# A change to a kernel

A Trainium2 kernel in Tile for eight cores. Each change is traced through the code before it is run; then its result is given, and at the end why.

## The inputs

From the reference program:

~~~python
kernel_name = 'mk_macaron_d1_jaxref_r8_3c3bdf'
~~~

The reference program's inputs, by name, type and shape, before any split over the cores:

~~~text
L0_attn_x: bfloat16 [1, 1024, 256]
L0_attn_Wq: bfloat16 [256, 256]
L0_attn_bq: bfloat16 [256]
L0_attn_Wk: bfloat16 [256, 64]
L0_attn_bk: bfloat16 [64]
L0_attn_Wv: bfloat16 [256, 64]
L0_attn_bv: bfloat16 [64]
L0_attn_Wo: bfloat16 [256, 256]
L0_attn_bo: bfloat16 [256]
L0_ffn_gate_w: bfloat16 [16, 256]
L0_ffn_sgate_w: bfloat16 [1, 256]
L0_ffn_w13: bfloat16 [16, 352, 256]
L0_ffn_w2: bfloat16 [16, 256, 176]
L0_ffn_shared_gate_up_w: bfloat16 [1408, 256]
L0_ffn_shared_down_w: bfloat16 [256, 704]
~~~

## The kernel

This version passes the check below.

~~~python
import numpy as np
import concourse.bass as bass
from concourse import mybir
from concourse.kernels.custom_comms.mesh import (
    tile_mesh_allgather_device,
    tile_mesh_alltoall_device,
    tile_mesh_einops_device,
)
F32, BF, I32 = mybir.dt.float32, mybir.dt.bfloat16, mybir.dt.int32
AF, ALU, AX = mybir.ActivationFunctionType, mybir.AluOpType, mybir.AxisListType
GROUPS = [list(range(8))]
CORES = ("core_a", "core_b", "hbm")
EPS = 1e-5
NI = 440
KI = 110
Z_MIN, Z_MAX = 1e-20, 1e30
def input_shard_spec():
    return {
        "L0_ffn_w13": (CORES, None, None),
        "L0_ffn_w2": (CORES, None, None),
        "L0_ffn_shared_down_w": (None, CORES),
    }
def _core_table():
    tab = np.zeros((8, 128, 80), np.float32)
    p = np.arange(128)
    upper = p >= 64
    ab = (p % 32) // 16
    inv = 1.0 / 10000.0 ** (np.arange(0, 8, 2, dtype=np.float32) / 8)
    for c in range(8):
        pos = np.where(upper, 64 * (15 - c) + p - 64, 64 * c + p).astype(np.float32)
        f = np.outer(pos, inv.astype(np.float32))
        tab[c, :, 0:8] = np.repeat(np.cos(f), 2, axis=1)
        s = np.repeat(np.sin(f), 2, axis=1)
        s[:, 0::2] *= -1
        tab[c, :, 8:16] = s
        for i in range(1, 8):
            m = float(c + i < 8)
            k = i - 1
            tab[c, :, 16 + k] = np.where(ab == 0, 1 - m, m)
            tab[c, :, 23 + k] = np.where(ab == 1, m, 0)
            tab[c, :, 30 + k] = np.where(ab == 1, 1 - m, 0)
            tab[c, :, 37 + k] = m
            tab[c, :, 44 + k] = np.where(upper, 1 - m, 0)
            tab[c, :, 51 + k] = np.where(upper, 0, 1 - m)
            tab[c, :, 58 + k] = np.where(upper, 1, m)
            tab[c, :, 65 + k] = np.where(upper, 0, 1 - m)
        tab[c, :, 72] = ab == 0
        tab[c, :, 73] = ab == 1
    return tab
def _safe_table():
    t = np.zeros((8, 128, 3, 9, 128), np.float32)
    q = np.arange(128)[:, None] % 64
    key = np.arange(128)[None, :]
    row_ab = np.arange(128) % 32 // 16
    for c in range(8):
        for i in range(9):
            first_b = c + i < 8
            for ab in range(2):
                if i == 0:
                    ok = (key < 64) | (key - 64 <= q) if ab else np.zeros((128, 128), bool)
                elif i == 8:
                    ok = (key <= q) & (key < 64) if ab == 0 else np.zeros((128, 128), bool)
                else:
                    mine = np.where(key < 64, first_b, True) == bool(ab)
                    ok = np.broadcast_to(mine, (128, 128))
                t[c, :, ab, i] = np.where(ok, 0.0, -1e30)
            kab = 1 if i == 0 else 0 if i == 8 else np.where(np.arange(128) < 64, int(first_b), 1)
            t[c, :, 2, i] = np.where(row_ab[:, None] == kab, -1.0, 0.0)
    return t
def _static_table():
    t = np.zeros((128, 392), np.float32)
    p = np.arange(128)
    t[:, 0:128] = np.eye(128)
    q = np.arange(64)
    t[:, 128:192] = (p[:, None] % 64) == q[None]
    t[:, 192:256] = np.where((p[:, None] < 64) | ((p[:, None] - 64) <= q[None]), 0.0, -1e30)
    t[:, 256:320] = np.where(p[:, None] % 64 <= q[None], 0.0, -1e30)
    for ab in range(2):
        for j in range(4):
            for d in range(9):
                t[32 * j + 16 * (1 - ab) + d, 320 + 36 * ab + 9 * j + d] = 1.0
    return t
def kernel(tc, ins, outs):
    nc = tc.nc
    import ml_dtypes
    ins = {k: v.ap() if hasattr(v, "ap") and callable(v.ap) else v[:] for k, v in ins.items()}
    core_tab = nc.inline_tensor(_core_table(), name="core_tab")
    stat_tab = nc.inline_tensor(_static_table().astype(ml_dtypes.bfloat16), name="stat_tab")
    safe_tab = nc.inline_tensor(_safe_table().astype(ml_dtypes.bfloat16), name="safe_tab")
    x_in = ins["L0_attn_x"][0]
    out = outs[0][0]
    mm, tr = nc.tensor.matmul, nc.tensor.transpose
    act, V = nc.scalar.activation, nc.vector
    from contextlib import ExitStack
    with ExitStack() as es:
        cp = es.enter_context(tc.sbuf_pool(name="consts", bufs=1))
        wk = es.enter_context(tc.sbuf_pool(name="work", bufs=3))
        stat = cp.tile([128, 392], BF, name="stat")
        xin = cp.tile([128, 8, 256], BF, name="xin")
        w13n = cp.tile([88, 8, 256], BF, name="w13n")
        shn = cp.tile([88, 2, 256], BF, name="shn")
        w2n = cp.tile([128, 2, NI], BF, name="w2n")
        gn = cp.tile([19, 256], BF, name="gn")
        tab = cp.tile([128, 80], F32, name="tab")
        xown = cp.tile([128, 256], BF, name="xown")
        wqkv = cp.tile([128, 2, 704], BF, name="wqkv")
        bqkv = cp.tile([1, 704], BF, name="bqkv")
        wo = cp.tile([128, 2, 256], BF, name="wo")
        bo = cp.tile([1, 256], BF, name="bo")
        ones = cp.tile([1, 128], BF, name="ones")
        ET = mybir.EngineType
        w13 = ins["L0_ffn_w13"].flatten_outer_dims()
        w2 = ins["L0_ffn_w2"]
        shw = ins["L0_ffn_shared_gate_up_w"]
        ld = tc.manual_schedule(engines={ET.SP, ET.PE, ET.Activation, ET.DVE})
        es.enter_context(ld)
        nc.sync.dma_start(out=xin[:, 0:4], in_=x_in[0:512].rearrange("(p b) h -> p b h", b=4))
        nc.scalar.dma_start(out=xin[:, 4:8], in_=x_in[512:1024].rearrange("(p b) h -> p b h", b=4))
        nc.sync.dma_start(out=stat[:], in_=stat_tab[:])
        nc.scalar.dma_start(out=w13n[:], in_=w13.rearrange("(q p) h -> p q h", p=88))
        nc.sync.dma_start(out=gn[0:16], in_=ins["L0_ffn_gate_w"][:])
        nc.sync.dma_start(out=gn[18:19], in_=ins["L0_ffn_sgate_w"][:])
        for e in range(2):
            nc.sync.dma_start(
                out=w2n[:, :, e * 176 : (e + 1) * 176],
                in_=w2[e].rearrange("(k p) i -> p k i", p=128),
            )
        nc.sync.dma_start(
            out=w2n[:, :, 352:440],
            in_=ins["L0_ffn_shared_down_w"].rearrange("(k p) i -> p k i", p=128),
        )
        pid = nc.gpsimd.partition_id()
        nc.gpsimd.dma_start(out=gn[16:18], in_=ins["L0_ffn_gate_w"][bass.ds(pid * 2, 2)])
        nc.gpsimd.dma_start(out=shn[:], in_=shw.rearrange("(t r) h -> r t h", t=2)[bass.ds(pid * 88, 88)])
        nc.gpsimd.dma_start(out=tab[:], in_=core_tab[bass.ds(pid, 1)].rearrange("o p f -> (o p) f"))
        nc.gpsimd.dma_start(out=xown[0:64], in_=x_in[bass.ds(pid * 64, 64)])
        nc.gpsimd.dma_start(out=xown[64:128], in_=x_in[bass.ds(960 - pid * 64, 64)])
        nc.sync.dma_start(out=wqkv[:, :, 192:448], in_=ins["L0_attn_Wq"].rearrange("(k p) n -> p k n", p=128))
        nc.sync.dma_start(out=wqkv[:, :, 0:64], in_=ins["L0_attn_Wk"].rearrange("(k p) n -> p k n", p=128))
        nc.sync.dma_start(out=wqkv[:, :, 64:128], in_=ins["L0_attn_Wv"].rearrange("(k p) n -> p k n", p=128))
        nc.sync.dma_start(out=bqkv[:, 192:448], in_=ins["L0_attn_bq"].unsqueeze(0))
        nc.sync.dma_start(out=bqkv[:, 0:64], in_=ins["L0_attn_bk"].unsqueeze(0))
        nc.sync.dma_start(out=bqkv[:, 64:128], in_=ins["L0_attn_bv"].unsqueeze(0))
        nc.sync.dma_start(out=wo[:], in_=ins["L0_attn_Wo"].rearrange("(k p) n -> p k n", p=128))
        nc.sync.dma_start(out=bo[:], in_=ins["L0_attn_bo"].unsqueeze(0))
        for o in range(2):
            for dst, a, n in ((128, 0, 64), (448, 192, 256)):
                nc.gpsimd.tensor_copy(
                    wqkv[:, :, dst + o : dst + n : 2], wqkv[:, :, a + 1 - o : a + n : 2]
                )
                nc.gpsimd.tensor_copy(bqkv[:, dst + o : dst + n : 2], bqkv[:, a + 1 - o : a + n : 2])
        ident = stat[:, 0:128]
        istack = stat[:, 128:192]
        zer = cp.tile([128, 512], BF, name="zer")
        V.memset(zer[:], 0.0)
        V.memset(ones[:], 1.0)
        onec = cp.tile([128, 1], BF, name="onec")
        V.memset(onec[:], 1.0)
        epsb = cp.tile([128, 1], F32, name="epsb")
        V.memset(epsb[:], EPS)
        w2T = cp.tile([128, 4, 256], BF, name="w2T")
        V.memset(w2T[96:128], 0.0)
        qpad = cp.tile([128, 8, 4, 2, 2, 8], BF, name="qpad")
        V.memset(qpad[:], 0.0)
        vst = cp.tile([128, 9, 8, 32], BF, name="vst")
        V.memset(vst[:], 0.0)
        WT = cp.tile([128, 2, 2 * NI], BF, name="WT")
        gT = cp.tile([128, 2, 19], BF, name="gT")
        WTall = cp.tile([128, 8, 2, 2 * NI], BF, name="WTall")
        w2Tall = cp.tile([128, 8, 4, 256], BF, name="w2Tall")
        xnT = cp.tile([128, 8, 2, 128], BF, name="xnT")
        part = cp.tile([128, 8, 256], BF, name="part")
        got = cp.tile([128, 8, 256], BF, name="got")
        LNEXP = lambda: nc.scalar.preload_act_table_set("natural_log_exp_and_others")
        SILU = lambda: nc.scalar.preload_act_table_set("silu_and_others")
        def rsqrt(var, dst, n):
            l = wk.tile([128, n], F32, tag="l%d" % n, name="l")
            act(l[:], var, AF.Ln, bias=epsb[:])
            act(dst, l[:], AF.Exp, scale=-0.5)
        def router(lg, n, own, coef_e, coef_s):
            ne = own[1] - own[0]
            ncol = max(16, own[1])
            shp = lambda c, nm: wk.tile([128, n, c], F32, tag="%s%d" % (nm, n), name=nm)
            top, ls, th = shp(8, "top"), shp(18, "ls"), shp(19, "th")
            for t in range(n):
                V.max(top[:, t], lg[:, t, 0:16])
            act(th[:, :, 18:19], lg[:, :, ncol : ncol + 1], AF.Tanh, scale=0.5)
            yield
            V.tensor_tensor(
                ls[:, :, 0:ncol], top[:, :, 0:1].to_broadcast([128, n, ncol]), lg[:, :, 0:ncol], ALU.subtract
            )
            act(th[:, :, 0:ncol], ls[:, :, 0:ncol], AF.Tanh, scale=0.5)
            mk = shp(ne, "mk")
            V.tensor_tensor(
                mk[:], lg[:, :, own[0] : own[1]], top[:, :, 3:4].to_broadcast([128, n, ne]), ALU.is_ge
            )
            V.tensor_scalar(coef_s, th[:, :, 18:19], 0.25, 0.25, ALU.mult, ALU.add)
            yield
            V.tensor_scalar(th[:, :, 0:ncol], th[:, :, 0:ncol], 1.0, None, ALU.add)
            yield
            rc, sm, rs = shp(18, "rc"), shp(1, "sm"), shp(1, "rs")
            V.reciprocal(rc[:, :, 0:ncol], th[:, :, 0:ncol])
            yield
            V.tensor_reduce(sm[:], rc[:, :, 0:16], AX.X, ALU.add)
            V.scalar_tensor_tensor(mk[:], rc[:, :, own[0] : own[1]], 0.5, mk[:], ALU.subtract, ALU.mult)
            yield
            V.tensor_scalar(sm[:], sm[:], 2.0, -16.0, ALU.mult, ALU.add)
            yield
            V.reciprocal(rs[:], sm[:])
            yield
            V.tensor_tensor(coef_e, mk[:], rs[:].to_broadcast([128, n, ne]), ALU.mult)
        def weave(steps, fill=()):
            fill = list(fill)
            for _ in steps:
                if fill:
                    fill.pop(0)()
            for f in fill:
                f()
        def ffn_gu(ps, xT, wt):
            g = ps.tile([128, NI], F32, tag="g", name="g", bufs=2)
            u = ps.tile([128, NI], F32, tag="u", name="u", bufs=2)
            for k in range(2):
                mm(g[:], lhsT=xT[k], rhs=wt[:, k, 0:NI], start=k == 0, stop=k == 1)
            for k in range(2):
                mm(u[:], lhsT=xT[k], rhs=wt[:, k, NI : 2 * NI], start=k == 0, stop=k == 1)
            sg = wk.tile([128, NI], F32, tag="sg", name="sg")
            act(sg[:], g[:], AF.Silu)
            return sg, u
        def ffn_tr(ps, gu, coefs, tick, reverse):
            sg, u = gu
            h = wk.tile([128, NI], BF, tag="h", name="h")
            for (a, b), cf in zip(((0, 176), (176, 352), (352, 440)), coefs):
                V.scalar_tensor_tensor(h[:, a:b], sg[:, a:b], cf, u[:, a:b], ALU.mult, ALU.mult)
                tick()
            hp = ps.tile([128, 4, 128], BF, tag="hp", name="hp", bufs=2)
            for k in range(4):
                tr(hp[0:KI, k], h[:, k * KI : (k + 1) * KI], ident)
            hT = wk.tile([KI, 4, 128], BF, tag="hT", name="hT")
            src = hp[0:KI]
            if reverse:
                nc.scalar.copy(
                    hT[:].rearrange("i k (d a) -> i k d a", d=8), src.rearrange("i k (d a) -> i k d a", d=8)[:, :, ::-1]
                )
            else:
                nc.scalar.copy(hT[:], src)
            return hT
        def ffn_down(hT, w2t, out_ps, start, stop):
            for k in range(4):
                mm(out_ps, lhsT=hT[:, k], rhs=w2t[0:KI, k], start=start and k == 0, stop=stop and k == 3)
        def ffn(ps, n, xT, wt, w2t, coefs, out_ps, start, stop, done, tick=lambda: None, at=lambda t: None, reverse=lambda t: False):
            gus, hTs = {}, {}
            gus[0] = ffn_gu(ps, xT(0), wt(0))
            for t in range(n + 1):
                if t + 1 < n:
                    gus[t + 1] = ffn_gu(ps, xT(t + 1), wt(t + 1))
                at(t)
                if t == n - 1:
                    hTs[t] = ffn_tr(ps, gus.pop(t), coefs(t), tick, reverse(t))
                if t >= 1:
                    o = out_ps(t - 1)
                    ffn_down(hTs.pop(t - 1), w2t(t - 1), o, start(t - 1), stop(t - 1))
                    done(t - 1, o)
                    tick()
                if t < n - 1:
                    hTs[t] = ffn_tr(ps, gus.pop(t), coefs(t), tick, reverse(t))
        with tc.psum_pool(name="psA", bufs=1) as ps:
            LNEXP()
            mv = cp.tile([128, 8, 2], F32, name="mv")
            rstd = cp.tile([128, 8], F32, name="rstd")
            lg = ps.tile([128, 8, 19], F32, tag="lg", name="lg", bufs=1)
            state = {"wrm": ps.tile([128, 512], F32, tag="g", name="wrm", bufs=2)}
            def warm(n, w=512):
                for i in range(n):
                    mm(state["wrm"][:, 0:w], lhsT=zer[:, 0:128], rhs=zer[:, 0:w], start=True, stop=True)
            warm(12)
            coef = cp.tile([128, 8, 3], F32, name="coef")
            sts, xns = {}, {}
            def stats(t):
                sts[t] = wk.tile([128, 6], F32, tag="st8", name="st8", bufs=8)
                V.bn_stats(sts[t][:], xin[:, t])
            def norm(t):
                xns[t] = wk.tile([128, 256], BF, tag="xn", name="xn", bufs=8)
                V.tensor_scalar(xns[t][:], xin[:, t], mv[:, t, 0:1], rstd[:, t : t + 1], ALU.subtract, ALU.mult)
            def ln_tr(t, copy=None):
                xp = ps.tile([128, 2, 128], BF, tag="hp", name="xp", bufs=2)
                for k in range(2):
                    tr(xp[:, k], xns[t][:, k * 128 : (k + 1) * 128], ident)
                (copy or nc.scalar.copy)(xnT[:, t], xp[:])
            def logits(t):
                for k in range(2):
                    mm(lg[:, t], lhsT=xnT[:, t, k], rhs=gT[:, k], start=k == 0, stop=k == 1)
            blocks = [w13n[:, 0], w13n[:, 1], w13n[:, 4], w13n[:, 5], shn[:, 0]]
            blocks += [w13n[:, 2], w13n[:, 3], w13n[:, 6], w13n[:, 7], shn[:, 1]]
            gp = ps.tile([128, 2, 20], BF, tag="out", name="gp", bufs=1)
            for k in range(2):
                tr(gp[:, k, 0:19], gn[:, k * 128 : (k + 1) * 128], ident[0:19, 0:19])
            for b in range(2):
                for t in range(4 * b, 4 * b + 4):
                    stats(t)
                for t in range(4 * b, 4 * b + 4):
                    V.bn_aggr(mv[:, t], sts[t][:])
                rsqrt(mv[:, 4 * b : 4 * b + 4, 1], rstd[:, 4 * b : 4 * b + 4], 4)
                if b == 0:
                    nc.scalar.copy(gT[:], gp[:, :, 0:19])
            SILU()
            for t in range(4):
                norm(t)
            wps = [ps.tile([128, 2 * NI], BF, tag="u", name="wp", bufs=2) for k in range(2)]
            def wtr(k, which):
                for i in which:
                    tr(wps[k][:, i * 88 : (i + 1) * 88], blocks[i][:, k * 128 : (k + 1) * 128], ident[0:88, 0:88])
            own, sh = (0, 1, 2, 3, 5, 6, 7, 8), (4, 9)
            wtr(0, own)
            ln_tr(0, V.tensor_copy)
            ln_tr(1, V.tensor_copy)
            wtr(1, own)
            ln_tr(2, V.tensor_copy)
            ln_tr(3, V.tensor_copy)
            for k in range(2):
                wtr(k, sh)
            nc.scalar.copy(WT[:, 0], wps[0][:])
            V.tensor_copy(WT[:, 1], wps[1][:])
            for t in range(4):
                logits(t)
            w2p = ps.tile([KI, 4, 256], BF, tag="out", name="w2p", bufs=1)
            for hh in range(2):
                for k in range(4):
                    tr(w2p[:, k, hh * 128 : (hh + 1) * 128], w2n[:, hh, k * KI : (k + 1) * KI], ident)
            tile_mesh_allgather_device(tc, WTall[:], WT[:], "R p k f -> S p R k f", replica_groups=GROUPS)
            weave(
                router(lg[:, 0:4], 4, (16, 18), coef[:, 0:4, 0:2], coef[:, 0:4, 2:3]),
                [lambda t=t: norm(t) for t in range(4, 8)],
            )
            state["bg"] = iter(())
            def tick():
                next(state["bg"], None)
            def at(t):
                if t == 0:
                    for x in range(4, 8):
                        ln_tr(x)
                    nc.scalar.copy(w2T[0:KI], w2p[:])
                    for x in range(4, 8):
                        logits(x)
                if t == 1:
                    state["bg"] = router(lg[:, 4:8], 4, (16, 18), coef[:, 4:8, 0:2], coef[:, 4:8, 2:3])
                if t == 4:
                    for _ in state["bg"]:
                        pass
            def a2a(hf):
                tile_mesh_alltoall_device(
                    tc, got[64 * hf : 64 * hf + 64], part[:, 4 * hf : 4 * hf + 4], "R (S a) b c -> S (a b) R c",
                    sizes={"S": 8, "a": 16, "b": 4}, replica_groups=GROUPS,
                )
            def part_out(t, o):
                if t == 7:
                    V.tensor_copy(part[:, t], o)
                else:
                    nc.scalar.copy(part[:, t], o)
                if t == 3:
                    a2a(0)
            ffn(
                ps, 8, lambda t: [xnT[:, t, k] for k in range(2)], lambda t: WT, lambda t: w2T,
                lambda t: [coef[:, t, i : i + 1] for i in range(3)],
                lambda t: ps.tile([128, 256], F32, tag="lg" if t == 7 else "out", name="op", bufs=1)[:],
                lambda t: True, lambda t: True, part_out, tick, at, lambda t: t >= 4,
            )
            a2a(1)
            LNEXP()
            state["wrm"] = ps.tile([128, 512], F32, tag="g", name="wrm2", bufs=2)
            warm(3)
            V.memset(vst[:, 0, :, 8], 1.0)
            V.memset(vst[:, 8, :, 24], 1.0)
            for i in range(1, 8):
                V.tensor_copy(vst[:, i, :, 8], tab[:, 57 + i : 58 + i].to_broadcast([128, 8]))
                V.tensor_copy(vst[:, i, :, 24], tab[:, 64 + i : 65 + i].to_broadcast([128, 8]))
        def layernorm(x, dst, nm, pool=cp):
            st = wk.tile([128, 6], F32, tag="st", name="st")
            V.bn_stats(st[:], x)
            m = pool.tile([128, 2], F32, name=nm + "mv")
            V.bn_aggr(m[:], st[:])
            l = pool.tile([128, 1], F32, name=nm + "l")
            rsqrt(m[:, 1:2], l[:], 1)
            V.tensor_scalar(dst, x, m[:, 0:1], l[:], ALU.subtract, ALU.mult)
        def finish(ps, pool, acc, safe=False):
            nS = 1 if safe else 3
            oT = pool.tile([128, 512], BF, name="oT")
            nc.scalar.copy(oT[:, 0:256], acc[0][:, 0:256])
            V.tensor_copy(oT[:, 256:512], acc[1][:, 0:256])
            yo = ps.tile([128, 1024], F32, tag="S", name="yo", bufs=nS)[:, 0:256]
            mm(yo, lhsT=ones[:], rhs=bo[:], start=True, stop=False)
            for k in range(2):
                mm(yo, lhsT=ident, rhs=x1h[:, k], start=False, stop=False)
            ot = ps.tile([128, 8, 4, 9], F32, tag="S" if not safe else "ot", name="ot", bufs=nS)
            for sh in range(8):
                for ab in range(2):
                    mm(
                        ot[64 * ab : 64 * ab + 64, sh].rearrange("p j d -> p (j d)"),
                        lhsT=oT[:, sh * 64 : (sh + 1) * 64], rhs=stat[:, 320 + 36 * ab : 356 + 36 * ab],
                        start=True, stop=True, skip_group_check=True,
                    )
            rz = pool.tile([128, 8, 4, 1], F32, name="rz")
            V.reciprocal(rz[:], ot[:, :, :, 8:9])
            zz = None if safe else pool.tile([128, 8, 4], F32, name="zz")
            on = pool.tile([128, 4, 2, 4, 8], BF, name="on")
            for s in range(2):
                V.tensor_tensor(
                    on[:, :, s].rearrange("p j h d -> p h j d"), ot[:, s * 4 : s * 4 + 4, :, 0:8],
                    rz[:, s * 4 : s * 4 + 4].to_broadcast([128, 4, 4, 8]), ALU.mult,
                )
            if not safe:
                state["wrm"] = ps.tile([128, 512], F32, tag="S", name="wrm5", bufs=nS, padded_shape=[128, 1024])
                warm(2)
            onf = on[:].rearrange("p j s h d -> p (j s h d)")
            onT = pool.tile([128, 2, 128], BF, name="onT")
            op = ps.tile([128, 2, 128], BF, tag="misc", name="onp", bufs=2)
            for k in range(2):
                tr(op[:, k], onf[:, k * 128 : (k + 1) * 128], ident)
            V.tensor_copy(onT[:], op[:])
            if not safe:
                tile_mesh_allgather_device(tc, w2Tall[:], w2T[:], "R p k f -> S p R k f", replica_groups=GROUPS)
                nc.gpsimd.dma_start(
                    out=stab[:], in_=safe_tab[bass.ds(pid, 1)].rearrange("o p a i k -> (o p) a i k")
                )
            if not safe:
                warm(1)
            for k in range(2):
                mm(yo, lhsT=onT[:, k], rhs=wo[:, k], start=False, stop=k == 1)
            xn3 = pool.tile([128, 256], BF, name="xn3")
            if not safe:
                warm(4)
            layernorm(yo, xn3[:], "n3", pool)
            SILU()
            if not safe:
                nc.scalar.copy(zz[:], ot[:, :, :, 8])
            nc.scalar.copy(x2[:], yo)
            xp = ps.tile([128, 2, 128], BF, tag="misc", name="xp3", bufs=2)
            for k in range(2):
                tr(xp[:, k], xn3[:, k * 128 : (k + 1) * 128], ident)
            if not safe:
                warm(1)
            xT3 = pool.tile([128, 2, 128], BF, name="xT3")
            V.tensor_copy(xT3[:], xp[:])
            return xT3, zz
        x2 = cp.tile([128, 256], F32, name="x2")
        x1h = cp.tile([128, 2, 256], BF, name="x1h")
        stab = cp.tile([128, 3, 9, 128], BF, name="stab")
        kvs = cp.tile([128, 256], BF, name="kvs")
        kva = cp.tile([128, 8 * 256], BF, name="kva")
        with tc.psum_pool(name="psB", bufs=1) as ps:
            Ss = {}
            def bias(i, jj):
                Ss[i, jj] = ps.tile([128, 2, 512], F32, tag="S", name="S", bufs=3)
                bias_mm(i, jj)
            def bias_mm(i, jj):
                S = Ss[i, jj]
                if i in (0, 8):
                    b = stat[:, 192:256] if i == 0 else stat[:, 256:320]
                    for x in range(2):
                        mm(
                            S[:, x], lhsT=ident, rhs=b.unsqueeze(1).to_broadcast([128, 8, 64]),
                            start=True, stop=False, skip_group_check=True,
                        )
            rs = ps.tile([128, 256], F32, tag="misc", name="rs", bufs=2)
            mm(rs[:], lhsT=ident, rhs=xown[:], start=True, stop=False, skip_group_check=True)
            for hf in range(2):
                H = slice(64 * hf, 64 * hf + 64)
                for r in range(8):
                    mm(rs[H], lhsT=ident[H, H], rhs=got[H, r], start=False, stop=r == 7, skip_group_check=True)
            bias(0, 0)
            bias(0, 1)
            bias_mm(0, 0)
            xn2 = cp.tile([128, 256], BF, name="xn2")
            layernorm(rs[:], xn2[:], "n2")
            xp = ps.tile([128, 2, 128], BF, tag="misc", name="xp", bufs=2)
            for k in range(2):
                tr(xp[:, k], xn2[:, k * 128 : (k + 1) * 128], ident)
            bias_mm(0, 1)
            qq = ps.tile([128, 1024], F32, tag="S", name="qq", bufs=3)[:, 0:512]
            mm(qq, lhsT=ones[:], rhs=bqkv[:, 192:704], start=True, stop=False)
            xT2 = cp.tile([128, 2, 128], BF, name="xT2")
            nc.scalar.copy(xT2[:], xp[:])
            x1f = cp.tile([128, 256], F32, name="x1f")
            nc.scalar.copy(x1f[:], rs[:])
            xTaa = cp.tile([128, 2, 2, 64], BF, name="xTaa")
            V.tensor_copy(xTaa[:], xp[:, :, 0:64].unsqueeze(2).to_broadcast([128, 2, 2, 64]))
            for k in range(2):
                mm(qq, lhsT=xT2[:, k], rhs=wqkv[:, k, 192:704], start=False, stop=k == 1)
            kv = ps.tile([128, 512], F32, tag="misc", name="kv", bufs=2)
            mm(kv[:, 0:192], lhsT=ones[:], rhs=bqkv[:, 0:192], start=True, stop=False, skip_group_check=True)
            mm(kv[:, 192:256], lhsT=ones[:], rhs=bqkv[:, 64:128], start=False, stop=False, skip_group_check=True)
            for k in range(2):
                mm(kv[:, 0:192], lhsT=xT2[:, k], rhs=wqkv[:, k, 0:192], start=False, stop=k == 1, skip_group_check=True)
            for k in range(2):
                l = xTaa[:, k].rearrange("p a b -> p (a b)")
                mm(kv[:, 192:256], lhsT=l, rhs=wqkv[:, k, 64:128], start=False, stop=k == 1, skip_group_check=True)
            bias_mm(0, 1)
            bias_mm(0, 1)
            cos, sin = tab[:, 0:8], tab[:, 8:16]
            def rope(x, xr, n, nm):
                t1 = cp.tile([128, n, 8], F32, name=nm + "1")
                t2 = cp.tile([128, n, 8], F32, name=nm + "2")
                for t, v, w in ((t1, x, cos), (t2, xr, sin)):
                    V.tensor_tensor(
                        t[:], v.rearrange("p (n d) -> p n d", d=8), w.unsqueeze(1).to_broadcast([128, n, 8]), ALU.mult
                    )
                return t1, t2
            nc.scalar.copy(kvs[:, 128:192], kv[:, 64:128])
            nc.scalar.copy(kvs[:, 192:256], kv[:, 192:256])
            q1, q2 = rope(qq[:, 0:256], qq[:, 256:512], 32, "qr")
            k1, k2 = rope(kv[:, 0:64], kv[:, 128:192], 8, "kr")
            q1v = q1[:].rearrange("p (j s h) d -> p j s h d", j=4, s=2)
            q2v = q2[:].rearrange("p (j s h) d -> p j s h d", j=4, s=2)
            for s in range(2):
                for ab in range(2):
                    P = slice(64 * ab, 64 * ab + 64)
                    dst = qpad[P, s * 4 : s * 4 + 4, :, ab, s, :].rearrange("p h j d -> p j h d")
                    V.tensor_tensor(dst, q1v[P, :, s], q2v[P, :, s], ALU.add)
            kpad = cp.tile([128, 4, 2, 16], BF, name="kpad")
            k1v = k1[:].rearrange("p (j s) d -> p j (s d)", j=4).unsqueeze(2).to_broadcast([128, 4, 2, 16])
            k2v = k2[:].rearrange("p (j s) d -> p j (s d)", j=4).unsqueeze(2).to_broadcast([128, 4, 2, 16])
            V.tensor_tensor(kpad[:], k1v, k2v, ALU.add)
            ktp = ps.tile([128, 128], BF, tag="misc", name="ktp", bufs=2)
            tr(ktp[:], kpad[:].rearrange("p j a x -> p (j a x)"), ident)
            nc.scalar.copy(kvs[:, 0:128], ktp[:])
            tile_mesh_allgather_device(
                tc, kva[:].rearrange("p (r f) -> p r f", r=8), kvs[:], "R p f -> S p R f", replica_groups=GROUPS
            )
            kd1 = cp.tile([128, 128], BF, name="kd1")
            kd2 = cp.tile([128, 64], BF, name="kd2")
            V.tensor_scalar(kd1[:], ktp[:], tab[:, 73:74], None, ALU.mult)
            V.tensor_scalar(kd2[:], ktp[:, 0:64], tab[:, 72:73], None, ALU.mult)
            qmp = ps.tile([128, 512], F32, tag="misc", name="qmp", bufs=2)
            for sh in range(8):
                mm(qmp[:, sh * 64 : (sh + 1) * 64], lhsT=qpad[:, sh].rearrange("p j a s d -> p (j a s d)"), rhs=istack, start=True, stop=True)
            qm = cp.tile([128, 512], BF, name="qm")
            bias(8, 0)
            nc.scalar.copy(qm[:], qmp[:])
            vab = kvs[:, 128:192].rearrange("p (g d) -> p g d", g=8)
            V.tensor_copy(vst[:, 0, :, 0:8], vab)
            V.tensor_copy(vst[:, 8, :, 16:24], kvs[:, 192:256].rearrange("p (g d) -> p g d", g=8))
            acc = [ps.tile([128, 512], F32, tag="misc", name="acc", bufs=2) for s in range(2)]
            scale = float(1.0 / np.sqrt(8.0))
            vpid = nc.vector.partition_id()
            order = [0, 8] + list(range(1, 8))
            def prep(i, dst=None):
                if i == 0:
                    return kd1[:]
                if i == 8:
                    return kd2[:]
                off = V.snap(((vpid + i) % 8) * 256)
                kst = wk.tile([128, 128], BF, tag="kst", name="kst")[:] if dst is None else dst
                t3 = wk.tile([128, 64], BF, tag="t3", name="t3")
                ka = kva[:, bass.ds(off, 64)]
                kb = kva[:, bass.ds(off + 64, 64)]
                V.tensor_scalar(kst[:, 0:64], ka, tab[:, 15 + i : 16 + i], None, ALU.mult)
                V.tensor_scalar(t3[:], kb, tab[:, 22 + i : 23 + i], None, ALU.mult)
                V.scalar_tensor_tensor(kst[:, 64:128], ka, tab[:, 29 + i : 30 + i], t3[:], ALU.mult, ALU.add)
                if dst is not None:
                    return None
                v1 = kva[:, bass.ds(off + 128, 64)].rearrange("p (g d) -> p g d", g=8)
                v2 = kva[:, bass.ds(off + 192, 64)].rearrange("p (g d) -> p g d", g=8)
                t4 = wk.tile([128, 8, 8], BF, tag="t4", name="t4")
                V.tensor_scalar(t4[:], v1, tab[:, 36 + i : 37 + i], None, ALU.mult)
                V.scalar_tensor_tensor(vst[:, i, :, 0:8], v2, tab[:, 43 + i : 44 + i], t4[:], ALU.mult, ALU.add)
                V.tensor_scalar(vst[:, i, :, 16:24], v1, tab[:, 50 + i : 51 + i], None, ALU.mult)
                return kst
            def scores(i, kst):
                P_ = wk.tile([128, 4, 512], BF, tag="P", name="P")
                if i == 8:
                    S = Ss.pop((8, 0))
                    for j in range(4):
                        R = slice(32 * j, 32 * j + 32)
                        H = slice(64 * (j // 2), 64 * (j // 2) + 64)
                        mm(S[H, j % 2], lhsT=kst[R, 0:64], rhs=qm[R], start=False, stop=True, skip_group_check=True)
                    act(P_[:, 0:2], S[:], AF.Exp, scale=scale)
                    return P_
                for jj in range(2):
                    if (i, jj) not in Ss:
                        bias(i, jj)
                    S = Ss.pop((i, jj))
                    for x in range(2):
                        j = jj * 2 + x
                        R = slice(32 * j, 32 * j + 32)
                        mm(S[:, x], lhsT=kst[R], rhs=qm[R], start=i != 0, stop=True, skip_group_check=True)
                    act(P_[:, 2 * jj : 2 * jj + 2], S[:], AF.Exp, scale=scale)
                return P_
            def values(n, i, P_):
                for s in range(2):
                    for j in range(4):
                        H = slice(64 * (j // 2), 64 * (j // 2) + 64) if i == 8 else slice(0, 128)
                        mm(
                            acc[s][32 * j : 32 * j + 32, 0:256],
                            lhsT=vst[H, i, 2 * j + s], rhs=P_[H, j % 2 if i == 8 else j, s * 256 : (s + 1) * 256],
                            start=n == 0, stop=n == 8, skip_group_check=True,
                        )
            late, kst = [], prep(0)
            for n, i in enumerate(order):
                cur = (n, i, scores(i, kst))
                if n < 8:
                    kst = prep(order[n + 1])
                late.append(cur)
                if n >= 2:
                    values(*late.pop(0))
                if n == 6:
                    V.tensor_copy(x1h[:, 0], x1f[:])
                    V.tensor_tensor(x1h[:, 1], x1f[:], x1h[:, 0], ALU.subtract)
            for x in late:
                values(*x)
            xT3, zz = finish(ps, cp, acc)
        def ffn2(ps, pool, xT3, yb, bg=iter(())):
            lg = ps.tile([128, 1, 17], F32, tag="lg", name="lg2", bufs=1)
            for k in range(2):
                mm(lg[:, 0], lhsT=xT3[:, k], rhs=g17[:, k], start=k == 0, stop=k == 1)
            coef2 = pool.tile([128, 1, 17], F32, name="coef2")
            weave(router(lg, 1, (0, 16), coef2[:, :, 0:16], coef2[:, :, 16:17]))
            yp = ps.tile([128, 256], F32, tag="lg", name="yp", bufs=1)
            ffn(
                ps, 8, lambda r: [xT3[:, k] for k in range(2)], lambda r: WTall[:, r], lambda r: w2Tall[:, r],
                lambda r: [coef2[:, 0, 2 * r : 2 * r + 1], coef2[:, 0, 2 * r + 1 : 2 * r + 2], coef2[:, 0, 16:17]],
                lambda r: yp[:], lambda r: r == 0, lambda r: r == 7, lambda r, o: None, lambda: next(bg, None),
            )
            V.tensor_tensor(yb[:], x2[:], yp[:], ALU.add)
        ENG3 = [ET.PE, ET.Activation, ET.DVE]
        def flag_steps(ps, zz):
            a = cp.tile([128, 32], F32, name="za")
            b = cp.tile([128, 32], F32, name="zb")
            g = cp.tile([128, 1], BF, name="zg")
            z = zz[:].rearrange("p a b -> p (a b)")
            P = nc.gpsimd
            P.tensor_scalar(a[:], z, Z_MIN, None, ALU.is_ge)
            P.tensor_scalar(b[:], z, Z_MAX, None, ALU.is_le)
            P.tensor_tensor(b[:], a[:], b[:], ALU.mult)
            for _ in range(14):
                yield
            V.tensor_reduce(g[:], b[:], AX.X, ALU.min)
            for _ in range(4):
                yield
            cnt = ps.tile([1, 1], F32, tag="out", name="cnt", bufs=1)
            mm(cnt[:], lhsT=g[:], rhs=onec[:], start=True, stop=True)
            for _ in range(2):
                yield
            V.tensor_scalar(bad[:], cnt[:], 127.5, None, ALU.is_lt)
        def safe_pass():
            with tc.sbuf_pool(name="safe", bufs=1) as fp:
                LNEXP()
                kall = fp.tile([128, 9, 128], BF, name="kall")
                V.tensor_copy(kall[:, 0], kd1[:])
                V.memset(kall[:, 8], 0.0)
                V.tensor_copy(kall[:, 8, 0:64], kd2[:])
                for i in range(1, 8):
                    prep(i, kall[:, i])
                mx = fp.tile([128, 2, 16], F32, name="mx")
                with tc.psum_pool(name="psM", bufs=1) as ps:
                    for c in range(16):
                        j, pair = c // 4, c % 4
                        R = slice(32 * j, 32 * j + 32)
                        s3 = ps.tile([128, 3, 512], F32, tag="s3", name="s3", bufs=2)
                        for x in range(3):
                            mm(
                                s3[:, x, 0:384], lhsT=qm[R, pair * 128 : (pair + 1) * 128],
                                rhs=kall[R, 3 * x : 3 * x + 3].rearrange("p i k -> p (i k)"), start=True, stop=True,
                            )
                        for ab in range(2):
                            tm = fp.tile([128, 3, 384], F32, tag="tm", name="tm", bufs=2)
                            V.tensor_tensor(
                                tm[:], s3[:, :, 0:384], stab[:, ab].rearrange("p (x i) k -> p x (i k)", x=3), ALU.add
                            )
                            V.tensor_reduce(mx[:, ab, c : c + 1], tm[:].rearrange("p x k -> p (x k)"), AX.X, ALU.max)
                    rm = fp.tile([128, 16], F32, name="rm")
                    V.tensor_reduce(rm[:], ident.rearrange("p (g c) -> p c g", c=16), AX.X, ALU.add)
                    mf = mx[:].rearrange("p a c -> p (a c)").unsqueeze(1).to_broadcast([128, 4, 32])
                    hi = fp.tile([128, 4, 32], BF, name="hi")
                    lo = fp.tile([128, 4, 32], BF, name="lo")
                    V.tensor_copy(hi[:], mf)
                    V.tensor_tensor(lo[:], mf, hi[:], ALU.subtract)
                    neg = []
                    for nm, v in (("h", hi), ("l", lo)):
                        mt = ps.tile([128, 128], BF, tag="mt", name="mt" + nm, bufs=2)
                        tr(mt[:], v[:].rearrange("p r c -> p (r c)"), ident)
                        mm_ = fp.tile([128, 16, 128], BF, name="mm" + nm)
                        V.tensor_tensor(
                            mm_[:], mt[:].unsqueeze(1).to_broadcast([128, 16, 128]),
                            rm[:].unsqueeze(2).to_broadcast([128, 16, 128]), ALU.mult,
                        )
                        neg.append(mm_)
                with tc.psum_pool(name="psF", bufs=1) as ps:
                    acc = [ps.tile([128, 512], F32, tag="misc", name="acc", bufs=2) for s in range(2)]
                    for n, i in enumerate(order):
                        K = 64 if i == 8 else 128
                        pt = fp.tile([128, 4, 512], BF, tag="pt", name="pt", bufs=2)
                        for j in range(4):
                            R = slice(32 * j, 32 * j + 32)
                            S = ps.tile([128, 512], F32, tag="Sf", name="S", bufs=2)
                            mm(S[0:K], lhsT=kall[R, i, 0:K], rhs=qm[R], start=True, stop=False, skip_group_check=True)
                            if i in (0, 8):
                                b = stat[0:K, 192:256] if i == 0 else stat[0:K, 256:320]
                                mm(
                                    S[0:K], lhsT=ident[0:K, 0:K], rhs=b.unsqueeze(1).to_broadcast([K, 8, 64]),
                                    start=False, stop=False, skip_group_check=True,
                                )
                            for x, ng in enumerate(neg):
                                mm(
                                    S[0:K], lhsT=stab[R, 2, i, 0:K],
                                    rhs=ng[R, 4 * j : 4 * j + 4].rearrange("p c q -> p (c q)"),
                                    start=False, stop=x == 1, skip_group_check=True,
                                )
                            act(pt[0:K, j], S[0:K], AF.Exp, scale=scale)
                        for s in range(2):
                            for j in range(4):
                                mm(
                                    acc[s][32 * j : 32 * j + 32, 0:256],
                                    lhsT=vst[0:K, i, 2 * j + s], rhs=pt[0:K, j, s * 256 : (s + 1) * 256],
                                    start=n == 0, stop=n == 8, skip_group_check=True,
                                )
                    xT3, _ = finish(ps, fp, acc, True)
                with tc.psum_pool(name="psG", bufs=1) as ps:
                    ffn2(ps, fp, xT3, yb)
        with tc.psum_pool(name="psC", bufs=1) as ps:
            yb = cp.tile([128, 256], BF, name="yb")
            bad = cp.tile([1, 1], I32, name="bad")
            g17 = cp.tile([128, 2, 17], BF, name="g17")
            nc.gpsimd.tensor_copy(g17[:, :, 0:16], gT[:, :, 0:16])
            nc.gpsimd.tensor_copy(g17[:, :, 16:17], gT[:, :, 18:19])
            ffn2(ps, cp, xT3, yb, flag_steps(ps, zz))
        with tc.If(nc.values_load(bad[0:1, 0:1], engines=ENG3, min_val=0, max_val=1) != 0):
            safe_pass()
        ya = cp.tile([128, 8, 256], BF, name="ya")
        outA = out[0:512].rearrange("(r p) h -> p r h", p=64)
        outB = out[512:1024].rearrange("(r p) h -> p r h", p=64)[:, ::-1]
        for hf, (eng, o) in enumerate(((nc.sync, outA), (nc.scalar, outB))):
            H = slice(64 * hf, 64 * hf + 64)
            tile_mesh_einops_device(
                tc, ya[H], yb[H], repeat="R p f -> S p R f", replica_groups=GROUPS, stream="y%d" % hf
            )
            eng.dma_start(out=o, in_=ya[H])
~~~

## The check

Each version is built for the chip and then run in the instruction-level simulator with its race detector on. The run must end, and the outputs must be finite and agree with the reference within bounds. A version can fail by a data race, a semaphore race, a deadlock, NaN or inf, wrong values, a read of memory that it has not written, or a refusal by the build. The simulator fills memory that was never written with NaN and refuses most reads of bytes that still belong to an earlier tile. Tile gives a tile its slot at its first write; tiles of one tag take their slots in the order in which the code first writes them, while other ready work may be reordered; a deadlock over slots is found when the kernel is built.

## Change 1, to the kernel above

~~~diff
--- before.py
+++ after.py
@@ -217,8 +217,8 @@
             for f in fill:
                 f()
         def ffn_gu(ps, xT, wt):
-            g = ps.tile([128, NI], F32, tag="g", name="g", bufs=2)
-            u = ps.tile([128, NI], F32, tag="u", name="u", bufs=2)
+            g = ps.tile([128, NI], F32, tag="g", name="g", bufs=3)
+            u = ps.tile([128, NI], F32, tag="u", name="u", bufs=3)
             for k in range(2):
                 mm(g[:], lhsT=xT[k], rhs=wt[:, k, 0:NI], start=k == 0, stop=k == 1)
             for k in range(2):
@@ -226,49 +226,51 @@
             sg = wk.tile([128, NI], F32, tag="sg", name="sg")
             act(sg[:], g[:], AF.Silu)
             return sg, u
-        def ffn_tr(ps, gu, coefs, tick, reverse):
+        def ffn_tr(hp, gu, coefs, tick, reverse, last):
             sg, u = gu
             h = wk.tile([128, NI], BF, tag="h", name="h")
             for (a, b), cf in zip(((0, 176), (176, 352), (352, 440)), coefs):
                 V.scalar_tensor_tensor(h[:, a:b], sg[:, a:b], cf, u[:, a:b], ALU.mult, ALU.mult)
                 tick()
-            hp = ps.tile([128, 4, 128], BF, tag="hp", name="hp", bufs=2)
             for k in range(4):
                 tr(hp[0:KI, k], h[:, k * KI : (k + 1) * KI], ident)
             hT = wk.tile([KI, 4, 128], BF, tag="hT", name="hT")
-            src = hp[0:KI]
-            if reverse:
-                nc.scalar.copy(
-                    hT[:].rearrange("i k (d a) -> i k d a", d=8), src.rearrange("i k (d a) -> i k d a", d=8)[:, :, ::-1]
-                )
-            else:
-                nc.scalar.copy(hT[:], src)
+            parts = ((nc.scalar.copy, 0, 2), (V.tensor_copy, 2, 4)) if last else ((nc.scalar.copy, 0, 4),)
+            for copy, a, b in parts:
+                dst, src = hT[:, a:b], hp[0:KI, a:b]
+                if reverse:
+                    dst = dst.rearrange("i k (d a) -> i k d a", d=8)
+                    src = src.rearrange("i k (d a) -> i k d a", d=8)[:, :, ::-1]
+                copy(dst, src)
             return hT
         def ffn_down(hT, w2t, out_ps, start, stop):
             for k in range(4):
                 mm(out_ps, lhsT=hT[:, k], rhs=w2t[0:KI, k], start=start and k == 0, stop=stop and k == 3)
-        def ffn(ps, n, xT, wt, w2t, coefs, out_ps, start, stop, done, tick=lambda: None, at=lambda t: None, reverse=lambda t: False):
+        def ffn(ps, hps, n, xT, wt, w2t, coefs, out_ps, start, stop, done, tick=lambda: None, at=lambda t: None, reverse=lambda t: False):
             gus, hTs = {}, {}
-            gus[0] = ffn_gu(ps, xT(0), wt(0))
+            for t in range(2):
+                gus[t] = ffn_gu(ps, xT(t), wt(t))
             for t in range(n + 1):
-                if t + 1 < n:
-                    gus[t + 1] = ffn_gu(ps, xT(t + 1), wt(t + 1))
+                if t + 2 < n:
+                    gus[t + 2] = ffn_gu(ps, xT(t + 2), wt(t + 2))
                 at(t)
                 if t == n - 1:
-                    hTs[t] = ffn_tr(ps, gus.pop(t), coefs(t), tick, reverse(t))
+                    hTs[t] = ffn_tr(hps[:, t % 2], gus.pop(t), coefs(t), tick, reverse(t), True)
                 if t >= 1:
                     o = out_ps(t - 1)
                     ffn_down(hTs.pop(t - 1), w2t(t - 1), o, start(t - 1), stop(t - 1))
                     done(t - 1, o)
                     tick()
                 if t < n - 1:
-                    hTs[t] = ffn_tr(ps, gus.pop(t), coefs(t), tick, reverse(t))
+                    hTs[t] = ffn_tr(hps[:, t % 2], gus.pop(t), coefs(t), tick, reverse(t), False)
         with tc.psum_pool(name="psA", bufs=1) as ps:
             LNEXP()
             mv = cp.tile([128, 8, 2], F32, name="mv")
             rstd = cp.tile([128, 8], F32, name="rstd")
-            lg = ps.tile([128, 8, 19], F32, tag="lg", name="lg", bufs=1)
-            state = {"wrm": ps.tile([128, 512], F32, tag="g", name="wrm", bufs=2)}
+            lo = ps.tile([128, 512], F32, name="lo")
+            lg = lo[:, 0:152].rearrange("p (t c) -> p t c", t=8)
+            hps = ps.tile([128, 2, 4, 128], BF, name="hps")
+            state = {"wrm": ps.tile([128, 512], F32, tag="g", name="wrm", bufs=3)}
             def warm(n, w=512):
                 for i in range(n):
                     mm(state["wrm"][:, 0:w], lhsT=zer[:, 0:128], rhs=zer[:, 0:w], start=True, stop=True)
@@ -282,16 +284,16 @@
                 xns[t] = wk.tile([128, 256], BF, tag="xn", name="xn", bufs=8)
                 V.tensor_scalar(xns[t][:], xin[:, t], mv[:, t, 0:1], rstd[:, t : t + 1], ALU.subtract, ALU.mult)
             def ln_tr(t, copy=None):
-                xp = ps.tile([128, 2, 128], BF, tag="hp", name="xp", bufs=2)
+                xp = hps[:, t % 2, 0:2]
                 for k in range(2):
                     tr(xp[:, k], xns[t][:, k * 128 : (k + 1) * 128], ident)
-                (copy or nc.scalar.copy)(xnT[:, t], xp[:])
+                (copy or nc.scalar.copy)(xnT[:, t], xp)
             def logits(t):
                 for k in range(2):
                     mm(lg[:, t], lhsT=xnT[:, t, k], rhs=gT[:, k], start=k == 0, stop=k == 1)
             blocks = [w13n[:, 0], w13n[:, 1], w13n[:, 4], w13n[:, 5], shn[:, 0]]
             blocks += [w13n[:, 2], w13n[:, 3], w13n[:, 6], w13n[:, 7], shn[:, 1]]
-            gp = ps.tile([128, 2, 20], BF, tag="out", name="gp", bufs=1)
+            gp = ps.tile([128, 2, 20], BF, tag="g", name="gp", bufs=3)
             for k in range(2):
                 tr(gp[:, k, 0:19], gn[:, k * 128 : (k + 1) * 128], ident[0:19, 0:19])
             for b in range(2):
@@ -305,7 +307,7 @@
             SILU()
             for t in range(4):
                 norm(t)
-            wps = [ps.tile([128, 2 * NI], BF, tag="u", name="wp", bufs=2) for k in range(2)]
+            wps = [ps.tile([128, 2 * NI], BF, tag="u", name="wp", bufs=3) for k in range(2)]
             def wtr(k, which):
                 for i in which:
                     tr(wps[k][:, i * 88 : (i + 1) * 88], blocks[i][:, k * 128 : (k + 1) * 128], ident[0:88, 0:88])
@@ -322,7 +324,7 @@
             V.tensor_copy(WT[:, 1], wps[1][:])
             for t in range(4):
                 logits(t)
-            w2p = ps.tile([KI, 4, 256], BF, tag="out", name="w2p", bufs=1)
+            w2p = ps.tile([KI, 4, 256], BF, tag="g", name="w2p", bufs=3)
             for hh in range(2):
                 for k in range(4):
                     tr(w2p[:, k, hh * 128 : (hh + 1) * 128], w2n[:, hh, k * KI : (k + 1) * KI], ident)
@@ -359,14 +361,14 @@
                 if t == 3:
                     a2a(0)
             ffn(
-                ps, 8, lambda t: [xnT[:, t, k] for k in range(2)], lambda t: WT, lambda t: w2T,
+                ps, hps, 8, lambda t: [xnT[:, t, k] for k in range(2)], lambda t: WT, lambda t: w2T,
                 lambda t: [coef[:, t, i : i + 1] for i in range(3)],
-                lambda t: ps.tile([128, 256], F32, tag="lg" if t == 7 else "out", name="op", bufs=1)[:],
+                lambda t: lo[:, 0:256] if t == 7 else lo[:, 256:512],
                 lambda t: True, lambda t: True, part_out, tick, at, lambda t: t >= 4,
             )
             a2a(1)
             LNEXP()
-            state["wrm"] = ps.tile([128, 512], F32, tag="g", name="wrm2", bufs=2)
+            state["wrm"] = ps.tile([128, 512], F32, tag="g", name="wrm2", bufs=3)
             warm(3)
             V.memset(vst[:, 0, :, 8], 1.0)
             V.memset(vst[:, 8, :, 24], 1.0)
@@ -607,21 +609,23 @@
             for x in late:
                 values(*x)
             xT3, zz = finish(ps, cp, acc)
-        def ffn2(ps, pool, xT3, yb, bg=iter(())):
-            lg = ps.tile([128, 1, 17], F32, tag="lg", name="lg2", bufs=1)
+        def ffn2(ps, pool, xT3, yb, flags=None):
+            lo = ps.tile([128, 512], F32, name="lo2")
+            lg, yp = lo[:, 256:273].unsqueeze(1), lo[:, 0:256]
+            hps = ps.tile([128, 2, 4, 128], BF, name="hps2")
             for k in range(2):
                 mm(lg[:, 0], lhsT=xT3[:, k], rhs=g17[:, k], start=k == 0, stop=k == 1)
             coef2 = pool.tile([128, 1, 17], F32, name="coef2")
             weave(router(lg, 1, (0, 16), coef2[:, :, 0:16], coef2[:, :, 16:17]))
-            yp = ps.tile([128, 256], F32, tag="lg", name="yp", bufs=1)
+            bg = flags(lo[0:1, 511:512]) if flags else iter(())
             ffn(
-                ps, 8, lambda r: [xT3[:, k] for k in range(2)], lambda r: WTall[:, r], lambda r: w2Tall[:, r],
+                ps, hps, 8, lambda r: [xT3[:, k] for k in range(2)], lambda r: WTall[:, r], lambda r: w2Tall[:, r],
                 lambda r: [coef2[:, 0, 2 * r : 2 * r + 1], coef2[:, 0, 2 * r + 1 : 2 * r + 2], coef2[:, 0, 16:17]],
-                lambda r: yp[:], lambda r: r == 0, lambda r: r == 7, lambda r, o: None, lambda: next(bg, None),
+                lambda r: yp, lambda r: r == 0, lambda r: r == 7, lambda r, o: None, lambda: next(bg, None), lambda t: next(bg, None) if t == 1 else None,
             )
-            V.tensor_tensor(yb[:], x2[:], yp[:], ALU.add)
+            V.tensor_tensor(yb[:], x2[:], yp, ALU.add)
         ENG3 = [ET.PE, ET.Activation, ET.DVE]
-        def flag_steps(ps, zz):
+        def flag_steps(cnt, zz):
             a = cp.tile([128, 32], F32, name="za")
             b = cp.tile([128, 32], F32, name="zb")
             g = cp.tile([128, 1], BF, name="zg")
@@ -630,16 +634,9 @@
             P.tensor_scalar(a[:], z, Z_MIN, None, ALU.is_ge)
             P.tensor_scalar(b[:], z, Z_MAX, None, ALU.is_le)
             P.tensor_tensor(b[:], a[:], b[:], ALU.mult)
-            for _ in range(14):
+            for _ in range(6):
                 yield
-            V.tensor_reduce(g[:], b[:], AX.X, ALU.min)
-            for _ in range(4):
-                yield
-            cnt = ps.tile([1, 1], F32, tag="out", name="cnt", bufs=1)
-            mm(cnt[:], lhsT=g[:], rhs=onec[:], start=True, stop=True)
-            for _ in range(2):
-                yield
-            V.tensor_scalar(bad[:], cnt[:], 127.5, None, ALU.is_lt)
+            V.tensor_scalar(bad[:], cnt, 127.5, None, ALU.is_lt)
         def safe_pass():
             with tc.sbuf_pool(name="safe", bufs=1) as fp:
                 LNEXP()
@@ -721,7 +718,7 @@
             g17 = cp.tile([128, 2, 17], BF, name="g17")
             nc.gpsimd.tensor_copy(g17[:, :, 0:16], gT[:, :, 0:16])
             nc.gpsimd.tensor_copy(g17[:, :, 16:17], gT[:, :, 18:19])
-            ffn2(ps, cp, xT3, yb, flag_steps(ps, zz))
+            ffn2(ps, cp, xT3, yb, lambda cnt: flag_steps(cnt, zz))
         with tc.If(nc.values_load(bad[0:1, 0:1], engines=ENG3, min_val=0, max_val=1) != 0):
             safe_pass()
         ya = cp.tile([128, 8, 256], BF, name="ya")
~~~

### Trace

1. Hunks in order.
 - `ffn_gu`: tags "g" and "u" go from 2 to 3 bufs.
 - `ffn_tr`: takes an `hp` view, and the last trip splits its copy between ACT and DVE.
 - `ffn`: two gate/up pairs are issued ahead, and `hps[:, t % 2]` replaces tag "hp".
 - psA: `lo` is one bank holding `lg` in columns 0:152. `hps` is one fixed tile. `wrm`, `gp` and `w2p` move to tag "g", and `wps` uses "u" with 3 bufs. The down outputs become `lo[:, 256:512]`, or `lo[:, 0:256]` for t = 7.
 - `ffn2`: `lo2` holds `yp` in 0:256, `lg` in 256:273 and the flag cell in `lo[0:1, 511:512]`; `hps2` is new, and an `at` callback is added.
 - `flag_steps`: takes `cnt`; the yields drop from 14 to 6, and the reduce, the `cnt` tile and its matmul are gone.
 - The call site passes a lambda.

2. PSUM space. In psA, `lo` is 512 fp32 = 2048 bytes, one bank. `hps` is 2·4·128 bf16 = 2048 bytes, one bank. Each "g" tile is at most 2048 bytes (`wrm` 512 fp32, `w2p` 4·256 bf16 = 2048), and "u" is 1760 bytes. The sum is 1 + 1 + 3 + 3 = 8 banks, and the PSUM page of the Trainium skill gives 8. psC and psG hold `lo2`, `hps2`, 3 g and 3 u, again 8. It fits exactly.

3. Slots of "g" in psA. First writes run `wrm`, `gp`, `w2p`, g0, g1, g2. `warm(12)` ends the use of `wrm`; `nc.scalar.copy(gT[:], gp[:, :, 0:19])` ends `gp`; `nc.scalar.copy(w2T[0:KI], w2p[:])` ends `w2p`, but only in `at(0)`. At t = 0, `gus[2] = ffn_gu(...)` comes before `at(0)`, and its Silu precedes the w2T copy on ACT. Does g2 need w2p's slot, closing a cycle on ACT? With g0 in one free slot and g1 in another, `act(sg[:], g[:], AF.Silu)` of trip 0 frees g0's slot, and it precedes g2 in program order. Slots come from a free pool, so g2 can take that one; only a strict rotation would force it onto w2p. The printed lines do not decide a rotation, so a deadlock remains only a residual possibility.

4. Slots of "u". `wps` takes two, u0 the third. u1 and u2 take the wps slots, released by `nc.scalar.copy(WT[:, 0], wps[0][:])` and `V.tensor_copy(WT[:, 1], wps[1][:])`, both before ffn. u3 at t = 1 needs u0, last read by the three `scalar_tensor_tensor` of `ffn_tr` at t = 0, already issued. At t = 5, u7 needs u4, read at t = 4. No cycle appears.

5. `sg` in work has 3 bufs: sg0, sg1, sg2 are live at t = 0, and sg3 at t = 1 follows the reads of sg0 in `ffn_tr(0)`. At t = 7 no further pair is issued. This fits.

6. `hps` halves. `ln_tr(t)` writes `hps[:, t % 2, 0:2]` and copies it to xnT; t = 0, 1, 2, 3 alternate halves within one bank. The tile framework tracks same-bank accesses of two engines and orders them, so the PE transpose waits for the copy. In the last trip, t = 7, ACT reads k 0:2 and DVE reads k 2:4 of one bank. The PSUM page warns that two readers of one bank and quadrant collide; the bank tracker serializes that pair within a tensor. This costs time and no correctness. Shapes: with `reverse`, both sides become [110, 2, 8, 16], which match; `hT[:, a:b]` is contiguous.

7. `lo` in psA. Logits for t = 4..7 land in 76:152 during `at(0)`, before the first down output at t = 1 in 256:512. Each down group starts with `start` at k = 0 and clears bits over the whole bank, but data stays, and every logits group is complete by then. For t = 7 the output is `lo[:, 0:256]`, over lg; `at(4)` drains the router with `for _ in state["bg"]: pass`, so its reads come earlier in program order and the write waits on them. For t = 1 the output overwrites 256:512 after `part_out(0)` reads it. It holds.

8. `lo2` accumulation. `yp` opens at r = 0, k = 0 and closes at r = 7, k = 3. `lg[:, 0]` closes before it. A second `start` in the bank inside the group would clear yp's bits; the only remaining matmuls into `lo2` are those of lg and yp, so the sum survives.

9. The flag cell. `bg = flags(lo[0:1, 511:512])` passes column 511. Who writes it? Writes to `lo2`: lg covers columns 256 to 272, yp covers 0 to 255. Columns 273 to 511 have no writer. The old `mm(cnt[:], lhsT=g[:], rhs=onec[:], start=True, stop=True)` was the writer; it is removed along with `V.tensor_reduce(g[:], ...)`. Nothing in `ffn` or the new `at` lambda replaces it: that lambda only does `next(bg, None)` at t == 1. `g` and `onec` are now unused, and `b` is computed but read by nobody.

10. Is the read reached? Six yields mean the seventh `next` runs `V.tensor_scalar(bad[:], cnt, 127.5, None, ALU.is_lt)`. At t = 0, `ffn_tr` ticks 3 times (1, 2, 3); at t = 1, `at` gives 4, the tick after `done` gives 5, and `ffn_tr` gives 6 and 7. So during h(1), DVE reads `lo2[0, 511]`. Those bytes are either never written or left from a psB tile in the same bank. A matmul's `start` clears bits and writes no data in columns it does not address, so neither lg nor yp fills the cell. The read happens unconditionally, before the branch on `bad`. Even without refusal, the flag would no longer depend on z.

11. Weighing. The read in step 10 is certain on every schedule and is met in psC, before `tc.If`. The slot question of step 3 would come earlier, at build, but needs an allocation rule that the lines do not show. The other accesses are closed by bank tracking and by space. The forecast is a read of PSUM that this tile never wrote, at `bad`.

Verdict before the run: it reads memory that it has not written, or goes out of bounds (chance of passing: 3 in 100).

### Result

The version read memory that it had not written, or went out of bounds.

~~~text
concourse.bass_interp.WorkerFailure: Worker process crashed during simulation: 1 (exit code 1), 2 (exit code 1), 3 (exit code 1), 4 (exit code 1), 5 (exit code 1), 6 (exit code 1), 7 (exit code 1)
Worker 1 raised RuntimeError: Attempt to read data for psum tensor lo2_998 (id: 55) accessed memory that's potentially conflicting with
- qmp_685 (line 534, id: 32)
(The other workers' errors are in this exception's `raised`, and on stderr.)
~~~

## Trying a fix

Steps 9 and 10 found it: the refused tensor `lo2_998` (id 55) is the bank holding the writerless flag cell, and `qmp_685` (line 534, id 32) is the psB tile whose bytes remain. The cell needs its reduce and matmul back, before `yp` opens.

~~~diff
--- before.py
+++ after.py
@@ -635,4 +635,9 @@
             P.tensor_scalar(b[:], z, Z_MAX, None, ALU.is_le)
             P.tensor_tensor(b[:], a[:], b[:], ALU.mult)
+            for _ in range(2):
+                yield
+            V.tensor_reduce(g[:], b[:], AX.X, ALU.min)
+            yield
+            mm(cnt, lhsT=g[:], rhs=onec[:], start=True, stop=True)
             for _ in range(6):
                 yield
~~~

The reduce falls on the third `next` and the matmul on the fourth, in the `at` call at t == 1, before `ffn_down` opens `yp`; its `start` therefore clears no open sum. The read falls on the tenth of 33 calls. No bank is added. The remaining risk is that this read comes while `yp` is open, in other columns; bank tracking orders it. A second fault in psC or in the branch may also have been hidden. Chance of passing: 88 in 100.

The patched version passed the check.

The run confirms that the cell now has a writer ahead of its read; on a chip the patched version was not run. The patch cures the fault: `bad` depends on z again. It keeps the shared bank and gives up only the removal of the reduce and matmul. The cause says the pair is needed "before `yp` opens": inside the group its `start=True` would clear yp's bits.

## Why change 1 failed

The stated check decides the case: it refuses a read of bytes that still belong to an earlier tile. Before the change `cnt` was a tile of its own, and its matmul wrote it ahead of the read. By the PSUM page of the Trainium skill, a later `start` clears bits and not data, so the restored count survives the opening of yp's group.

A chip would also read leftover bytes, so `bad` would not depend on z. By the code the leftover is likely qmp's zero padding, which would force `safe_pass()` every time; not run.

The trace in hindsight. The forecast was right. Step 9 decided it, and step 10 showed that the read is reached; its count of the ticks holds.

One phrase in step 9 is false as worded: "`b` is computed but read by nobody". `P.tensor_tensor(b[:], a[:], b[:], ALU.mult)` reads it; only its product has no reader.

Step 1 miscounts the yields: 14 to 6 is the first loop alone, and in all they drop from 20 (14 + 4 + 2) to 6. The patched version has 9. Step 1 also says that `wrm` moves to tag "g". It had that tag before, and only its bufs change from 2 to 3; `gp` and `w2p` do move, from tag "out".

Step 10 left open "never written or left from a psB tile"; the message settles it for the latter.

Step 3 left a slot deadlock open because the allocation rule is not printed. The run reached simulation, so the build found none; the patched version keeps those lines and passes.

To carry over. When a small result is moved into a cell of a shared PSUM tile and its producing lines are edited too, list every writer's column range and check that one covers the cell before its read; a `start` elsewhere in the bank writes no data there.
